# A change to a kernel

A Trainium2 kernel in Tile for eight cores. Each change is traced through the code before it is run; then its result is given, and at the end why.

## The inputs

From the reference program:

~~~python
kernel_name = 'mk_xattn_ffn_d1_seqx_r4_a0ad05'
~~~

The reference program's inputs, by name, type and shape, before any split over the cores:

~~~text
x: bfloat16 [4, 1024, 256]
ctx_1024: bfloat16 [4, 77, 256]
L0_xattn_Wq: bfloat16 [256, 256]
L0_xattn_Wkv: bfloat16 [256, 512]
L0_xattn_Wout: bfloat16 [256, 256]
L0_xattn_bout: bfloat16 [256]
L0_ffn_w_fc: bfloat16 [1024, 256]
L0_ffn_b_fc: bfloat16 [1024]
L0_ffn_w_proj: bfloat16 [256, 1024]
L0_ffn_b_proj: bfloat16 [256]
~~~

## The kernel

This version passes the check below. Parts that the changes do not touch are left out, as marked.

~~~python
import concourse.bass as bass
from concourse import mybir
F32 = mybir.dt.float32
BF = mybir.dt.bfloat16
F16 = mybir.dt.float16
I32 = mybir.dt.int32
ALU = mybir.AluOpType
ACTF = mybir.ActivationFunctionType
AX = mybir.AxisListType
N_CTX = 77
EPS = 1e-5
TINY = 2.0 ** -126
LOGIT_BOUND = 60.0
EARLY = 2
BIAS1 = {'v1': 88, 'v3': -11, 'flag': 50, 'stat3': 26, 'post2': 49, 'v00': 117, 'stat2': 32, 'vc': 37, '': 37, 'x0': 31, 'v0': 62, 'fc1': 96, 'unit': 26, 'fc0': -8, 'sq': 42, 'sums': -22, 'v2': 140, 'head1': 31, 'head3': 13, 'post1': 15, 'weights': 47, 'head2': 42, 'gelu': -6, 'post0': 44}
BIAS2 = {'sums': 40, 'ffn0': 36, 'last': 57, 'ffn2': 24, 'unit': 34, 'ffn1': 28}
NEG = -1e30
def input_shard_spec():
    batch = ("core_a", "core_b")
    every = ("core_a", "core_b", "hbm")
    return {
        "x": (batch, None, None),
        "ctx_1024": (batch, None, None),
        "L0_ffn_w_fc": (every, None),
        "L0_ffn_w_proj": (None, every),
    }
class Op:
    def __init__(self, eng, dur, fn, deps, key, alloc, free):
        self.eng, self.dur, self.fn, self.deps, self.key = eng, dur, fn, list(deps), key
        self.alloc, self.free, self.start, self.after = alloc, free, None, None
class Graph:
    SLOTS = {"m": 3, "s": 2, "o": 1, "p": 4, "pp": 2}
    LOOKAHEAD = 0.12
    def __init__(self):
        self.ops, self.tag = [], ""
    def add(self, eng, dur, fn, deps=(), key=0.0, alloc=None, free=None):
        op = Op(eng, dur, fn, [d for d in deps if d is not None], key, alloc, free)
        op.tag = self.tag
        self.ops.append(op)
        return op
    def chain(self, parts, deps, key, alloc=None):
        a = None
        for dur, fn in parts:
            a = self.add("PE", dur, fn, [*deps, a] if a is None else [a], key, alloc)
            alloc = None
        return a
    def emit_plain(self):
        for op in self.ops:
            op.fn()
    def rank(self, hints, bias):
        after = {id(op): [] for op in self.ops}
        for op in self.ops:
            for d in [*op.deps, op.after]:
                if d is not None and id(d) in after:
                    after[id(d)].append(op)
        for a, b in hints:
            after[id(a)].append(b)
        tail = {}
        def walk(op):
            if id(op) not in tail:
                tail[id(op)] = op.dur + max((walk(n) + (0.2 if n.eng != op.eng else 0.0) for n in after[id(op)]), default=0.0)
            return tail[id(op)]
        for op in self.ops:
            op.key = -walk(op) - bias.get(op.tag, 0.0)
    def emit(self, busy=None, held=None, filler=None):
# ... lines 66 to 70 left out
        todo = list(self.ops)
        own = {"ACT": 0.1, "DVE": 0.13, "POOL": 0.1}
        order = []
        while todo:
# ... lines 75 to 102 left out
        order.sort(key=lambda op: op.start)
# ... lines 104 to 115 left out
def kernel(tc, ins, outs):
# ... lines 117 to 120 left out
    GROUPS = [list(range(8))]
    vec, act, pool, pe, sync = nc.vector, nc.scalar, nc.gpsimd, nc.tensor, nc.sync
    consts = tc.tile_pool(name="consts", bufs=1)
    work = tc.tile_pool(name="work", bufs=3)
    pbuf = tc.tile_pool(name="pbuf", bufs=4)
    psS = tc.tile_pool(name="psS", bufs=2, space=bass.MemoryType.PSUM)
    psO = tc.tile_pool(name="psO", bufs=1, space=bass.MemoryType.PSUM)
    psM = tc.tile_pool(name="psM", bufs=3, space=bass.MemoryType.PSUM)
    with consts as cp, work as wp, pbuf as pp, psS as sp, psO as op_, psM as mp:
        def ctile(shape, dt, name):
            return cp.tile(shape, dt, name=name)
        def stile():
            return sp.tile([128, 2, 512], F32, name="s")
# ... lines 134 to 168 left out
        wk0 = ctile([128, 2, 16, 32], BF, "wk0")
# ... lines 170 to 175 left out
        kT = ctile([128, 4, 9 * 128], BF, "kT")
        xT = ctile([128, 2, 8 * 128], F16, "xT")
        cT = ctile([128, 2, 128], BF, "cT")
# ... lines 179 to 182 left out
        NPART = 2
        ppart = [ctile([128, 16, 128], BF, f"ppart{i}") for i in range(NPART)]
        zind = ctile([128, 92], BF, "zind")
        pm = ctile([128, 65], BF, "pm")
# ... lines 187 to 201 left out
        flag = ctile([1, 1], I32, "flag")
        pscr = [ctile([128, 8, 128], BF, f"pscr{i}") for i in range(2)]
        xTv = xT[:].rearrange("p k (t m two) -> p k t m two", t=8, two=2)
        def rstd_act(dst, var, bias):
            act.activation(dst, var, ACTF.Ln, bias=bias)
            act.activation(dst, dst, ACTF.Exp, scale=-0.5)
        def stats(t0, t1):
            st = wp.tile([128, 8, 6], F32, name="st1")
            for t in range(t0, t1):
                vec.bn_stats(st[:, t, :], xk[:, t, :])
            for t in range(t0, t1):
                vec.bn_aggr(mv1[:, t, :], st[:, t, :])
        def trans_x(ps, t):
            for k in range(2):
                for i in range(2):
                    pe.matmul(ps[:, k, 128 * i:128 * i + 128], xk[:, t + i, 128 * k:128 * k + 128], diag[:, t + i, :],
                              start=k == 0 and i == 0, stop=k == 1 and i == 1, skip_group_check=True)
        def x_evac(ps, t, k0, k1):
            vec.tensor_scalar(xT[:, k0:k1, 128 * t:128 * t + 256], ps[:, k0:k1], 60000.0, -60000.0, ALU.min, ALU.max)
        def center(ps, src):
            for k in range(2):
                for kk in range(2):
                    pe.matmul(ps[:, k, :], (Cd if k == kk else Co)[:], src(kk), start=kk == 0, stop=kk == 1)
        def mk_diag(t0, t1):
            for t in range(t0, t1):
                vec.tensor_scalar_mul(diag[:, t, :], ident[:], scl[:, t:t + 1])
        def k_evac(eng, ps, g, t):
            eng(kT[:, g:g + 2, 128 * (t + 1):128 * (t + 3)], ps)
        def q_mm(ps, c, g):
            for k in range(2):
                pe.matmul(ps, wqp[:, k, 4 * g:4 * g + 4, :], xTv[:, k, 2 * c:2 * c + 2, :, bass.ds(par_pe, 1)],
                          start=k == 0, stop=k == 1)
        def k_mm(ps, g, t):
            for k in range(2):
                pe.matmul(ps, wkp[:, k, 4 * g:4 * g + 4, :], xT[:, k, 128 * t:128 * t + 256], start=k == 0, stop=k == 1)
        def v_mm(ps, s):
            for k in range(2):
                if s == 0:
                    pe.matmul(ps, cT[:, k, :], wk_d[:, k, 256:512], start=k == 0, stop=k == 1)
                else:
                    pe.matmul(ps, xT[:, k, 128 * (s - 1):128 * s], wvc[:, k, :], start=k == 0, stop=k == 1)
        def v_evac(ps, s0, s1):
            act.copy(vaug[:, s0:s1, :, 0:16], ps.rearrange("p s (h d) -> p s h d", h=16))
        def scatter_q(c, engs):
            qv = qz[c][:].rearrange("p (g hh) q -> p g hh q", hh=4)
            for hh in range(4):
                if engs[hh]:
                    engs[hh](qv[32 * hh:32 * hh + 32, :, hh, :], qT[32 * hh:32 * hh + 32, c, :, :])
        def units(c):
            slots = {0: ["p", 1, 0], 3: ["p", 7, 0, 1, 2, 3, 4, 5, 6]}.get(c) or list(range(2 * c + 2)) + ["p"]
            if c == 0:
                slots = [1, "p", 0]
            r = []
            for s in slots:
                if s == "p":
                    r.append((c, "part", 0, 2 * c + 2))
                else:
                    r += [(c, "full", gp, s) for gp in range(2)]
            return r
        def do_s(u, ps):
            c, kind, gp, s = u
            for b in range(2):
                if kind == "full":
                    g = 2 * gp + b
                    pe.matmul(ps[:, b, :], kT[:, g, 128 * s:128 * s + 128], qz[c][:, 4 * g:4 * g + 4, :], start=True, stop=True)
                else:
                    for i in range(2):
                        g = 2 * b + i
                        pe.matmul(ps[:, b, 256 * i:256 * i + 256], kT[:, g, 128 * s:128 * s + 128],
                                  qz[c][:, 4 * g:4 * g + 4, 64:128], start=i == 0, stop=i == 1, skip_group_check=True)
        npart = [0]
        def do_exp(u, ps, pt=None):
            c, kind, gp, s = u
            if kind == "part":
                pt = ppart[npart[0] % NPART]
                npart[0] += 1
                act.activation(pt[:, :, 64:128], ps[:].rearrange("p b (h q) -> p (b h) q", h=8), ACTF.Exp, scale=0.25)
            else:
                if pt is None:
                    pt = pp.tile([128, 8, 128], BF, name="p")
                act.activation(pt[:].rearrange("p h q -> p (h q)"), ps[:].rearrange("p b n -> p (b n)"), ACTF.Exp, scale=0.25)
            return pt
        def do_mask(u, pt):
            c, kind, gp, s = u
            if kind == "part":
                vec.tensor_mul(pt[:, :, 64:128], pt[:, :, 64:128], mask[:])
            elif s == 2 * c + 1:
                vec.tensor_mul(pt[:, :, 0:64], pt[:, :, 0:64], mask[:, 0:8, :])
        def do_pv(u, pt, O, first):
            c, kind, gp, s = u
            rows = N_CTX if s == 0 else 128
            nh, h0 = (16, 0) if kind == "part" else (8, 8 * gp)
            for i in range(nh):
                pe.matmul(O[:, h0 + i, :], pt[0:rows, i, :], vaug[0:rows, s, h0 + i, :], start=first and i == 0,
                          stop=kind == "part", skip_group_check=True)
        def quant_max(src, nblk, tag):
            am = wp.tile([128, nblk], F32, name=f"{tag}_am")
            m = wp.tile([128, nblk], BF, name=f"{tag}_m")
            vec.tensor_reduce(am[:], src.rearrange("p (b i) -> p b i", i=32), AX.X, ALU.max, apply_absolute_value=True)
            vec.tensor_single_scalar(am[:].bitcast(I32), am[:].bitcast(I32), 0x7F800000, ALU.bitwise_and)
            vec.tensor_scalar(m[:], am[:], TINY, 24.0, ALU.max, ALU.mult)
            return m[:].unsqueeze(2).broadcast_to([128, nblk, 32])
        def blk(ap):
            return ap.rearrange("p (b i) -> p b i", i=32)
        def quant_free(src, dst, nblk, tag):
            m = quant_max(src, nblk, tag)
            vec.tensor_tensor(blk(dst), blk(src), m, ALU.add)
            vec.tensor_tensor(blk(dst), blk(dst), m, ALU.subtract)
        def mtile(shape, dt):
            return mp.tile(shape, dt, name="m")
        T = {}
        def put(name, tile):
            T[name] = tile
            return tile
        def b_head(G, tp, key, kl, rst, qz_ready, sc_eng):
            t, c = 2 * tp, tp
            n = f"h{tp}"
            vc, pc = vec.tensor_copy, pool.tensor_copy
            bank = "o" if tp == 1 else "m"
            dg = G.add("DVE", 0.33, lambda: mk_diag(t, t + 2), [rst], key) if tp > 1 else None
            o = G.add("PE", 0.27, lambda: trans_x(put(n + "x", (op_ if tp == 1 else mp).tile([128, 2, 256], F32, name=bank)), t),
                      [dg], key=key, alloc=bank)
            ex = G.add("DVE", 0.6, lambda: x_evac(T[n + "x"], t, 0, 2), [o], key, free=bank)
            def qmm(g):
                if g == 0:
                    put(n + "q", mtile([128, 4, 128], F32))
                for i in range(g, g + 2):
                    q_mm(T[n + "q"][:, i, :], c, i)
            qm = G.chain([(0.28, lambda g=g: qmm(g)) for g in (0, 2)], [ex], kl, "m")
            qe = G.add("DVE", 0.6, lambda: vc(qT[:, c], T[n + "q"][:]), [qm], kl, free="m")
            if sc_eng == "DVE":
                sc = [G.add("DVE", 0.8, lambda: scatter_q(c, [vc] * 4), [qe, qz_ready], kl)]
            else:
                sc = [G.add("DVE", 0.4, lambda: scatter_q(c, [vc, vc, None, None]), [qe, qz_ready], kl),
                      G.add("POOL", 1.1, lambda: scatter_q(c, [None, None, pc, pc]), [qe, qz_ready], kl)]
            ke = []
            for gp in range(2):
                def kmm(b, gp=gp):
                    if b == 0:
                        put(f"{n}k{gp}", mtile([128, 2, 256], F32))
                    k_mm(T[f"{n}k{gp}"][:, b, :], 2 * gp + b, t)
                km = G.chain([(0.27, lambda b=b, kmm=kmm: kmm(b)) for b in range(2)], [ex], kl, "m")
                ke.append(G.add("DVE", 0.6, lambda gp=gp: k_evac(vc, T[f"{n}k{gp}"][:], 2 * gp, t), [km], kl, free="m"))
            return ex, ke, sc, qe
        def b_v(G, t, key, deps):
            n = f"v{t}"
            def mm(i):
                if i == 0:
                    put(n, mtile([128, 2, 256], F32))
                v_mm(T[n][:, i, :], t + 1 + i)
            o = G.chain([(0.27, lambda i=i: mm(i)) for i in range(2)], deps, key, "m")
            return G.add("ACT", 0.48, lambda: v_evac(T[n][:], t + 1, t + 3), [o], key, free="m")
        def b_post(G, c, key, deps, okey, split=None):
            n = f"p{c}"
            halves = split or [(0, 16, deps)]
            def o1(h0, h1):
                if h0 == 0:
                    put(n + "rs", wp.tile([128, 16], F32, name="rs"))
                    put(n + "at", wp.tile([128, 16, 16], BF, name="at"))
                vec.reciprocal(T[n + "rs"][:, h0:h1], Os[c][:, h0:h1, 16])
            def o2(h0, h1):
                vec.tensor_mul(T[n + "at"][:, h0:h1], Os[c][:, h0:h1, 0:16],
                               T[n + "rs"][:, h0:h1].unsqueeze(2).broadcast_to([128, h1 - h0, 16]))
            def o3():
                tp = put(n + "t", mtile([128, 2, 128], BF))
                atf = T[n + "at"][:].rearrange("p h d -> p (h d)")
                for k in range(2):
                    pe.transpose(tp[:, k, :], atf[:, 128 * k:128 * k + 128], ident[:])
            def o4():
                vec.tensor_copy(put(n + "aT", wp.tile([128, 2, 128], BF, name="aT"))[:], T[n + "t"][:])
            def o5():
                yp = put(n + "y", mtile([128, 256], F32))
                for k in range(2):
                    pe.matmul(yp[:], T[n + "aT"][:, k, :], wo[:, k, :], start=k == 0, stop=k == 1)
            def o6():
                vec.tensor_add(put(n + "x", wp.tile([128, 256], F32, name="x1"))[:], T[n + "y"][:], xb[:, c, :])
            def o7():
                pool.tensor_add(x1b[:, c, :], T[n + "x"][:], bp_b[:])
            def o8():
                vec.bn_stats(put(n + "st", wp.tile([128, 6], F32, name="st2"))[:], T[n + "x"][:])
            def o9():
                vec.bn_aggr(put(n + "mv", wp.tile([128, 2], F32, name="mv2"))[:], T[n + "st"][:])
            def o10():
                y2 = put(n + "r", wp.tile([128, 1], F32, name="y2"))
                pool.tensor_scalar_add(y2[:], T[n + "mv"][:, 1:2], EPS)
                pool.tensor_tensor(y2[:], y2[:], half_t[:], ALU.pow)
            def o11():
                xn2 = put(n + "xn", wp.tile([128, 256], F32, name="xn2"))
                vec.tensor_scalar(xn2[:], T[n + "x"][:], T[n + "mv"][:, 0:1], T[n + "r"][:], ALU.subtract, ALU.mult)
            def o13():
                put(n + "q", wp.tile([128, 256], BF, name="t2"))
            def o14():
                tp = put(n + "u", mtile([128, 2, 128], BF))
                for k in range(2):
                    pe.transpose(tp[:, k, :], T[n + "q"][:, 128 * k:128 * k + 128], ident[:])
            def o15():
                vec.tensor_copy(xqT[:, :, 128 * c:128 * c + 128], T[n + "u"][:])
            done = []
            for h0, h1, d in halves:
                a = G.add("DVE", 0.1, lambda h0=h0, h1=h1: o1(h0, h1), d, okey)
                done.append(G.add("DVE", 0.07 + (h1 - h0) / 60, lambda h0=h0, h1=h1: o2(h0, h1), [a], okey, free="o" if h1 == 16 else None))
            B[f"free_o{c}"] = done[-1]
            a = G.add("PE", 0.14, o3, done, key, alloc="m")
            a = G.add("DVE", 0.2, o4, [a], key, free="m")
            a = G.add("PE", 0.27, o5, [a], key, alloc="m")
            a = G.add("DVE", 0.34, o6, [a, B.get(f"xb{c}")], key, free="m")
            B[f"x1b{c}"] = G.add("POOL", 0.63, o7, [a], key + 2)
            a = G.add("DVE", 0.34, o8, [a], key)
            a = G.add("DVE", 0.08, o9, [a], key)
            a = G.add("POOL", 0.7, o10, [a], key)
            a = G.add("DVE", 0.33, o11, [a], key)
            mo, a = b_quant(G, n + "z", lambda: T[n + "xn"][:], lambda: T[n + "q"][:], 8, key, [a], "DVE",
                            (lambda: pm[:, 0:64].rearrange("p (two b) -> p two b", two=2)[:, :, 0:8], lambda: pm[:, 0:8]) if split else
                            (lambda: cached([128, 8], BF, n + "zm")[:], lambda: cache[n + "zm"][:]), pre=o13, sub=not split)
            a = G.add("PE", 0.14, o14, [a], key, alloc="m")
            a = G.add("DVE", 0.2, o15, [a], key, free="m")
            return [a, b_turn(G, n + "mT", pm, pmT, 65, key, [mo], "ACT")] if split else [a]
        cache = {}
        def cached(shape, dt, name):
            if name not in cache:
                cache[name] = ctile(shape, dt, name)
            return cache[name]
        def b_quant(G, n, src, dst, nblk, key, deps, add_eng, m, pre=None, sub=False):
            w = nblk * 32
            fill, use = m
            def mb():
                return use().unsqueeze(2).broadcast_to([128, nblk, 32])
            def q1():
                if pre:
                    pre()
                vec.tensor_reduce(cached([128, nblk], F32, n + "am")[:], blk(src()), AX.X, ALU.max, apply_absolute_value=True)
            def q2():
                am = cache[n + "am"][:].bitcast(I32)
                vec.tensor_single_scalar(am, am, 0x7F800000, ALU.bitwise_and)
            def q3():
                o = fill()
                am = cache[n + "am"][:]
                if len(o.shape) == 3:
                    am = am.unsqueeze(1).broadcast_to(list(o.shape))
                vec.tensor_scalar(o, am, TINY, 24.0, ALU.max, ALU.mult)
            def q4():
                (vec if add_eng == "DVE" else pool).tensor_tensor(blk(dst()), blk(src()), mb(), ALU.add)
            a = G.add("DVE", 0.07 + w / 960, q1, deps, key)
            a = G.add("DVE", 0.08, q2, [a], key)
            b = a = G.add("DVE", 0.08, q3, [a], key)
            a = G.add(add_eng, 0.07 + w / 960 if add_eng == "DVE" else 0.05 + w / 485, q4, [a], key)
            if sub:
                a = G.add("DVE", 0.07 + w / 960, lambda: vec.tensor_tensor(blk(dst()), blk(dst()), mb(), ALU.subtract), [a], key)
            return b, a
        def b_turn(G, n, src, dst, rows, key, deps, eng="DVE"):
            def tr():
                pe.transpose(put(n, mtile([rows, 128], BF))[:], src[:], ident[:])
            o = G.add("PE", 0.1, tr, deps, key, alloc="m")
            return G.add(eng, 0.2, lambda: (vec.tensor_copy if eng == "DVE" else act.copy)(dst[:], T[n][:]), [o], key, free="m")
        def b_fc(G, c, key, deps):
            r = []
            for hf in range(2):
                def mm(i, hf=hf):
                    if i == 1:
                        put(f"f{c}{hf}", mtile([128, 512], F32))
                    fc_mm(T[f"f{c}{hf}"][:], c, hf, i, i == 1)
                def ev(hf=hf):
                    hs = slice(512 * hf, 512 * hf + 512)
                    vec.tensor_tensor(hb[:, c, hs], T[f"f{c}{hf}"][:], bfc_b[:, hs], ALU.add)
                o = G.chain([(0.27, lambda i=i, mm=mm: mm(i)) for i in (1, 2)], deps, key, "m")
                r.append(G.add("DVE", 0.6, ev, [o], key, free="m"))
            return r
        def b_weights(G, key):
            srcs = (lambda: wfc_d[:], lambda: wpj_d[:].rearrange("p a k -> p (a k)"))
            qs = []
            for i in range(2):
                qs.append(b_quant(G, f"w{i}", srcs[i], lambda i=i: T[f"wq{i}"][:], 8, key, (), "POOL",
                                  (lambda i=i: cached([128, 8], BF, f"wm{i}")[:], lambda i=i: cache[f"wm{i}"][:]),
                                  pre=lambda i=i: put(f"wq{i}", wp.tile([128, 256], BF, name=f"wq{i}")), sub=True)[1])
            def tr():
                ps = put("wt", mtile([128, 4, 128], BF))
                for k in range(2):
                    pe.transpose(ps[:, k, :], T["wq0"][:, 128 * k:128 * k + 128], ident[:])
                    pe.transpose(ps[:, 2 + k, :], T["wq1"][:, 128 * k:128 * k + 128], ident[:])
            def ev():
                vec.tensor_copy(put("wm", ctile([128, 512], BF, "wmine"))[:], T["wt"][:].rearrange("p a n -> p (a n)"))
            def comm():
                with tc.collective(replica_groups=GROUPS, shared_outs=[wT[:]], sems=1) as cc:
                    cc.remote_dma_broadcast_einops(wT[:], T["wm"][:], remote_sem=cc.sems[0], repeat="R p f -> S p R f")
                    cc.wait_inc(cc.sems[0], 16, acquire=[wT[:]])
# ... lines 487 to 490 left out
        def neg_hi(dst, ps):
            vec.tensor_scalar_mul(dst[0:64], ps, -1.0)
        def neg_lo(dst, ps):
            vec.scalar_tensor_tensor(dst[32:64], ps[32:64], -1.0, dst[32:64], ALU.mult, ALU.subtract)
        def b_sums_fc(G, key):
            for hf in range(2):
                def mm(k, hf=hf):
                    if k == 0:
                        put(f"bs{hf}", mtile([64, 512], F32))
                    pe.matmul(T[f"bs{hf}"][:], zind[:, 28 - 4 * k:92 - 4 * k], wT[:, 4 * hf:4 * hf + 4, 128 * k:128 * k + 128],
                              start=k == 0, stop=k == 1)
                sl = slice(512 * hf, 512 * hf + 512)
                a = G.chain([(0.27, lambda k=k, mm=mm: mm(k)) for k in range(2)], (), key, "m")
                a = G.add("DVE", 0.6, lambda hf=hf, sl=sl: neg_hi(Bfc[:, sl], T[f"bs{hf}"][:]), [a], key)
                B[f"Bfc{hf}"] = G.add("DVE", 0.6, lambda hf=hf, sl=sl: neg_lo(Bfc[:, sl], T[f"bs{hf}"][:]), [a], key, free="m")
        def b_sums_pj(G, key, deps):
            def mp_(r0):
                if r0 == 0:
                    put("bsp", mtile([64, 256], F32))
                for r in (r0, r0 + 1):
                    pe.matmul(T["bsp"][:], zind[:, 28 - 4 * r:92 - 4 * r], wT[:, r, 256:512], start=r == 0, stop=r == 7)
            a = G.chain([(0.27, lambda r=r: mp_(r)) for r in range(0, 8, 2)], deps, key, "m")
            a = G.add("DVE", 0.34, lambda: neg_hi(Bpj[:], T["bsp"][:]), [a], key)
            B["Bpj"] = G.add("DVE", 0.34, lambda: neg_lo(Bpj[:], T["bsp"][:]), [a], key, free="m")
        def fc_mm(ps, c, hf, i, first=False):
            if i == 0:
                pe.matmul(ps, pmT[:], Bfc[:, 512 * hf:512 * hf + 512], start=True, stop=False)
            else:
                pe.matmul(ps, xqT[:, i - 1, 128 * c:128 * c + 128], wT[:, 4 * hf:4 * hf + 4, 128 * (i - 1):128 * i],
                          start=first, stop=i == 2)
        def trans_h(ps, c, j0, j1):
            for j in range(j0, j1):
                pe.transpose(ps[:, j - j0, :], hq[:, c, 128 * j:128 * j + 128], ident[:])
        def proj_mm(ps, c, j0, j1):
            for j in range(j0, j1):
                pe.matmul(ps[:], hqT[:, c, j, :], wT[:, j, 256:512], start=False, stop=j == 7)
        def gather(c):
            with tc.collective(replica_groups=GROUPS, shared_outs=[eo[c][:]], sems=1) as cc:
                cc.remote_dma_broadcast_einops(eo[c][:], ob[:, c, :], remote_sem=cc.sems[0], repeat="R p f -> S p R f")
                cc.wait_inc(cc.sems[0], 16, acquire=[eo[c][:]])
            sync.dma_start(out=out[:, 256 * c:256 * c + 256, :].rearrange("b (p two) d -> p b two d", two=2),
                           in_=eo[c][:].rearrange("p (b two) d -> p b two d", two=2))
        def b_ffn2(G, c, key, deps, tail=False):
            tr, mos = [], []
            for hf in range(2):
# ... lines 536 to 541 left out
                o = G.add("PE", 0.27, lambda hf=hf: trans_h(put(f"t{c}{hf}", mtile([128, 4, 128], BF)), c, 4 * hf, 4 * hf + 4),
                          [q], key, alloc="m")
                def ev(j0, j1, fn, hf=hf):
                    return lambda: fn(hqT[:, c, 4 * hf + j0:4 * hf + j1], T[f"t{c}{hf}"][:, j0:j1])
                if not tail:
                    tr.append([G.add("ACT", 0.48, ev(0, 4, act.copy), [o], key, free="m") if c >= EARLY else
                               G.add("DVE", 0.34, ev(0, 4, vec.tensor_copy), [o], key, free="m")])
                else:
                    tr.append([G.add("ACT", 0.3, ev(0, 2, act.copy), [o], key),
                               G.add("DVE", 0.2, ev(2, 4, vec.tensor_copy), [o], key, free="m")])
            mo = b_turn(G, f"gmT{c}", gm[c], gmT[c], 64, key, mos, "ACT" if c >= EARLY else "DVE")
            def corr():
                pe.matmul(put(f"o{c}", mtile([128, 256], F32))[:], gmT[c][:], Bpj[:], start=True, stop=False)
            p = G.add("PE", 0.13, corr, [mo], key, alloc="m")
            p1 = p
            for j in range(0, 8, 2):
                p1 = G.add("PE", 0.27, lambda j=j: proj_mm(T[f"o{c}"], c, j, j + 2), [*tr[j // 4], p1], key)
            o = G.add("DVE", 0.34, lambda: vec.tensor_add(ob[:, c, :], T[f"o{c}"][:], x1b[:, c, :]),
                      [p1, B.get(f"x1b{c}")], key, free="m")
            o = G.add("POOL", 0.3, lambda: gather(c), [o], key)
            o = G.add("DMA", 1.5, lambda: None, [o], key)
            o = G.add(f"LINK{c}", 1.4, lambda: None, [o], key)
            o = B[f"out{c}"] = G.add("DMA", 1.6, lambda: None, [o], key)
            return o
        sqk = ctile([128, 4, 9 * 128], BF, "sqk")
        sqq = ctile([128, 4, 4, 128], BF, "sqq")
        kq = ctile([128, 32], BF, "kq")
        def b_flag(G, key, deps):
            def mm(g):
                if g == 0:
                    put("fl", mtile([128, 13, 16], F32))
                ps = T["fl"]
                for s in range(9):
                    pe.matmul(ps[:, s, 4 * g:4 * g + 4], sqk[:, g, 128 * s:128 * s + 128], ind[:],
                              start=True, stop=True, skip_group_check=True)
                for c in range(4):
                    pe.matmul(ps[:, 9 + c, 4 * g:4 * g + 4], sqq[:, c, g, :], ind[:],
                              start=True, stop=True, skip_group_check=True)
            def red():
                ps = T["fl"]
                vec.tensor_reduce(kq[:, 16:32], ps[:, 9:13, :].rearrange("p c h -> p h c"), AX.X, ALU.max)
                vec.tensor_reduce(kq[:, 0:16], ps[:, 0:9, :].rearrange("p s h -> p h s"), AX.X, ALU.max)
            def f1():
                vec.tensor_reduce(put("m32", wp.tile([32, 1], F32, name="m32"))[:], T["flt"][:], AX.X, ALU.max)
            def f2():
                vec.transpose(put("row", wp.tile([32, 32], F32, name="row"))[:], T["m32"][:].broadcast_to([32, 32]))
            def f3():
                vec.tensor_mul(put("pr", wp.tile([1, 16], F32, name="pr"))[:], T["row"][0:1, 0:16], T["row"][0:1, 16:32])
            def f4():
                vec.tensor_reduce(put("pm", wp.tile([1, 1], F32, name="pm"))[:], T["pr"][:], AX.X, ALU.max)
            def f5():
                vec.tensor_single_scalar(flag[:], T["pm"][:], 16.0 * LOGIT_BOUND * LOGIT_BOUND, ALU.is_le)
            a = None
            for g in range(4):
                a = G.add("PE", 0.34, lambda g=g: mm(g), [a, *deps], key, alloc="m" if g == 0 else None)
            a = G.add("DVE", 0.36, red, [a], key, free="m")
            a = G.add("PE", 0.1, lambda: pe.transpose(put("flt", mtile([32, 128], BF))[:], kq[:], ident[:]), [a], key, alloc="m")
            a = G.add("DVE", 0.2, f1, [a], key, free="m")
            for f in (f2, f3, f4, f5):
                a = G.add("DVE", 0.1, f, [a], key)
            return a
        seq = [u for c in range(4) for u in units(c)]
        starts = [0, 5, 14, 27, 44]
        S, Os, P, B = {}, {}, {}, {}
        def b_unit(G, i, s_deps, pv_deps, key_off=0.0, with_pv=True):
            u = seq[i]
            c, kind, gp, s = u
            if i not in S:
                def fs():
                    S[i] = stile()
                    do_s(u, S[i])
                B[f"S{i}"] = G.add("PE", 0.53, fs, s_deps, i + key_off, alloc="s")
                B[f"S{i}"].after = B.get(f"S{i - 1}")
            ptag = "pp" if kind == "part" else "p"
            e = G.add("ACT", 0.91, lambda: P.update({i: do_exp(u, S[i])}), [B.get(f"S{i}")],
                      i + key_off, alloc=ptag, free="s")
            e.after = B.get(f"E{i - 1}")
            B[f"E{i}"] = e
            if kind == "part" or s == 2 * c + 1:
                e = G.add("DVE", 0.6 if kind == "part" else 0.34, lambda: do_mask(u, P[i]), [e, B.get("mask")], i + 0.6 + key_off)
            def pv():
                if i == starts[c]:
                    Os[c] = op_.tile([128, 16, 17], F32, name="o")
                do_pv(u, P[i], Os[c], i == starts[c])
            if not with_pv:
                return None
            B[f"V{i}"] = G.add("PE", 0.4 if kind == "part" else 0.2, pv, [e, B.get(f"V{i - 1}"), *pv_deps], i + 2.3 + key_off,
                               alloc="o" if i == starts[c] else None, free=ptag)
            return B[f"V{i}"]
        act.preload_act_table_set("natural_log_exp_and_others")
        with tc.manual_schedule():
            par_pe = pe.partition_id() % 2
            vec.memset(warm[:].bitcast(F32), 0.0)
            pool.memset(ident[:], 1.0)
            pool.affine_select(out=ident[:], in_=ident[:], pattern=[[1, 128]], compare_op=ALU.is_equal,
                               fill=0.0, base=0, channel_multiplier=-1)
            vec.memset(Co[:], -1.0 / 256)
            vec.memset(eps_t[:], EPS)
            vec.memset(half_t[:], -0.5)
            pool.tensor_scalar_add(Cd[:], ident[:], -1.0 / 256)
            pool.memset(wqp[:].rearrange("p a h d -> p (a h d)").bitcast(F32), 0.0)
            pool.memset(wkp[:].rearrange("p a h d -> p (a h d)").bitcast(F32), 0.0)
            pool.memset(cT[:, :, N_CTX:128], 0.0)
            pool.memset(wk0[:].rearrange("p a h d -> p (a h d)").bitcast(F32), 0.0)
            for k in range(2):
                pool.tensor_copy(wk0[:, k, :, 0:16], wk_d[:, k, 0:256].rearrange("p (h d) -> p h d", h=16))
            vec.memset(qz[0][:].rearrange("p h q -> p (h q)").bitcast(F32), 0.0)
            wps = op_.tile([128, 512], F32, name="o")
            def warmup(n):
                for _ in range(n):
                    pe.matmul(wps[:], warm[:, 0:128], warm[:], start=True, stop=True)
            warmup(5)
            stats(0, 2)
            rstd_act(scl[:, 0:2], mv1[:, 0:2, 1], eps_t[:])
            mk_diag(0, 2)
            psA = mtile([128, 256], F32)
            for k in range(2):
                pe.matmul(psA[:], Co[:], wq_d[:, k, :], start=k == 0, stop=k == 1)
            vec.tensor_tensor(wqp[:, :, :, 0:16], wq_d[:].rearrange("p k (h d) -> p k h d", d=16),
                              psA[:].rearrange("p (h d) -> p h d", d=16).unsqueeze(1).broadcast_to([128, 2, 16, 16]), ALU.add)
            warmup(1)
            psB = mtile([128, 2, 256], F32)
            center(psB, lambda k: wk_d[:, k, 0:256])
            jk = wp.tile([128, 256], BF, name="jk")
            sm = wp.tile([128, 2], F32, name="sm")
            sq = wp.tile([128, 2], F32, name="sq")
            def sums(t):
                act.activation(jk[:], xk[:, 2 + t, :], ACTF.Identity, scale=1.0 / 256, accum_out=sm[:, t:t + 1])
                act.activation(jk[:], xk[:, 2 + t, :], ACTF.Square, scale=1.0 / 16, accum_out=sq[:, t:t + 1])
            sums(0)
            sums(1)
            vec.tensor_mul(sm[:], sm[:], sm[:])
            vec.tensor_sub(sq[:], sq[:], sm[:])
            act.copy(wkp[:, :, :, 0:16], psB[:].rearrange("p k (h d) -> p k h d", d=16))
            xps = mtile([128, 2, 256], F32)
            trans_x(xps, 0)
# ... lines 678 to 680 left out
            for k in range(2):
                pe.transpose(psC[:, k, 0:N_CTX], ctx_sb[0:N_CTX, 128 * k:128 * k + 128], ident[0:N_CTX, 0:N_CTX])
            act.copy(cT[:, :, 0:N_CTX], psC[:, :, 0:N_CTX])
            rstd_act(scl[:, 2:4], sq[:], eps_t[:])
            mk_diag(2, 4)
            qz0 = qz[0][:].rearrange("p (g hh) q -> p g hh q", hh=4)
# ... lines 687 to 689 left out
            G = Graph()
# ... lines 691 to 695 left out
            def zero_f32(ap):
                return lambda: pool.memset(ap, 0.0)
            def qz_flat(c):
                return qz[c][:].rearrange("p h q -> p (h q)").bitcast(F32)
            B["mask"] = G.add("POOL", 0.98, lambda: pool.tensor_copy(
                mask[:], mask2[:, bass.ds(par_pool, 1), :].broadcast_to([128, 16, 64])), key=-9)
            B["pp0"] = G.add("POOL", 0.46, zero_f32(ppart[0][:, :, 0:64].bitcast(F32)), key=-7)
            B["qz1"] = G.add("POOL", 0.89, zero_f32(qz_flat(1)), key=-6)
            B["ones"] = G.add("POOL", 0.64, lambda: pool.memset(vaug[:, :, :, 16:17], 1.0), key=-5)
            B["pp1"] = G.add("POOL", 0.46, zero_f32(ppart[1][:, :, 0:64].bitcast(F32)), key=-4)
            B["qz2"] = G.add("POOL", 0.89, zero_f32(qz_flat(2)), key=3)
            B["qz3"] = G.add("POOL", 0.89, zero_f32(qz_flat(3)), key=10)
            for c in range(4):
                B[f"xb{c}"] = G.add("POOL", 0.63, lambda c=c: pool.tensor_add(xb[:, c, :], xq[:, c, :], bo_b[:]), key=2 + 6 * c)
            def misc():
                pool.memset(ind[:], 1.0)
                pool.affine_select(out=ind[:], in_=ind[:], pattern=[[-32, 4]], compare_op=ALU.is_ge,
                                   fill=0.0, base=0, channel_multiplier=1)
                pool.affine_select(out=ind[:], in_=ind[:], pattern=[[32, 4]], compare_op=ALU.is_ge,
                                   fill=0.0, base=31, channel_multiplier=-1)
                pool.memset(zind[:], 0.0)
                for z in (28, 60):
                    pool.tensor_copy(zind[:, z:z + 4], ind[:])
                pool.memset(pm[:], 0.0)
                pool.memset(pm[:, 64:65], 1.0)
            B["misc"] = G.add("POOL", 1.0, misc, key=9)
            def sc0(eng, ps, gp, hhs):
                for hh in hhs:
                    r = slice(32 * hh, 32 * hh + 32)
                    eng(qz0[r, 2 * gp:2 * gp + 2, hh, :], ps[r])
            def k0mm(gp, b):
                if b == 0:
                    put(f"k0{gp}", mtile([128, 2, 256], F32))
                k_mm(T[f"k0{gp}"][:, b, :], 2 * gp + b, 0)
            def q0mm():
                ps = put("q01", mtile([128, 2, 128], F32))
                for b in range(2):
                    q_mm(ps[:, b, :], 0, 2 + b)
            ready0 = [[], []]
            o = G.add("ACT", 1.06, lambda: sc0(act.copy, psQ, 0, range(4)), [], -20, free="m")
            ready0[0].append(o)
            o = G.chain([(0.22, lambda b=b: k0mm(0, b)) for b in range(2)], [], -20, "m")
            ready0[0].append(G.add("DVE", 0.6, lambda: k_evac(vec.tensor_copy, T["k00"][:], 0, 0), [o], -20, free="m"))
            q1 = G.add("PE", 0.22, q0mm, [], -19, alloc="m")
            o = G.add("ACT", 0.53, lambda: sc0(act.copy, T["q01"], 1, (0, 1)), [q1], -19)
            ready0[1].append(G.add("DVE", 0.67, lambda: sc0(vec.tensor_copy, T["q01"], 1, (2, 3)), [o], -18, free="m"))
            o = G.chain([(0.22, lambda b=b: k0mm(1, b)) for b in range(2)], [], -18, "m")
            ready0[1].append(G.add("DVE", 0.6, lambda: k_evac(vec.tensor_copy, T["k01"][:], 2, 0), [o], -18, free="m"))
            G.tag = "vc"
            def vcen():
                center(put("vc", mtile([128, 2, 256], F32)), lambda k: wk_d[:, k, 256:512])
            o = G.add("PE", 0.53, vcen, [], 1.8, alloc="m")
            wv = G.add("ACT", 0.48, lambda: act.copy(wvc[:], T["vc"][:]), [o], 2.2, free="m")
            G.tag = "x0"
            def xk0():
                ps = put("x0", mtile([128, 4, 128], F32))
                for g in range(4):
                    for k in range(2):
                        pe.matmul(ps[:, g, :], wk0[:, k, 4 * g:4 * g + 4, :], cT[:, k, :], start=k == 0, stop=k == 1)
            o = G.add("PE", 0.53, xk0, (), 1.1, alloc="m")
            k0o = G.add("ACT", 0.48, lambda: act.copy(kT[:, :, 0:128], T["x0"][:]), [o], 1.1, free="m")
            G.tag = "v0"
            vv = {0: b_v(G, 0, 2.8, [wv, B["ones"]])}
            G.tag = "v00"
            def v00():
                v_mm(put("v00", mtile([128, 1, 256], F32))[:, 0], 0)
            o = G.add("PE", 0.27, v00, [B["ones"]], 2, alloc="m")
            v00o = G.add("ACT", 0.36, lambda: v_evac(T["v00"][:], 0, 1), [o], 3, free="m")
            heads = {}
            keys = {1: (-4, -3, 4), 2: (4, 6, 11), 3: (15, 17, 23)}
            for tp in (1, 2, 3):
                k0, k1, kv = keys[tp]
                G.tag = f"stat{tp}"
                if tp == 1:
                    rst = None
                else:
                    st = [G.add("DVE", 0.85, lambda t=2 * tp: stats(t, t + 2), (), k0)]
                    rst = G.add("ACT", 0.42, lambda t=2 * tp: rstd_act(scl[:, t:t + 2], mv1[:, t:t + 2, 1], eps_t[:]), st, k0)
                G.tag = f"head{tp}"
                heads[tp] = b_head(G, tp, k0, k1, rst, B[f"qz{tp}"], "POOL" if tp == 1 else "DVE")
                G.tag = f"v{tp}"
                vv[tp] = b_v(G, 2 * tp, kv, [wv, heads[tp][0]])
            G.tag = "sq"
            sqs = []
            for c in range(4):
                def fsq(c=c):
                    if c == 0:
                        pool.tensor_mul(sqk[:, :, 0:128], kT[:, :, 0:128], kT[:, :, 0:128])
                    pool.tensor_mul(sqk[:, :, 128 * (2 * c + 1):128 * (2 * c + 3)], kT[:, :, 128 * (2 * c + 1):128 * (2 * c + 3)],
                                    kT[:, :, 128 * (2 * c + 1):128 * (2 * c + 3)])
                sqs.append(G.add("POOL", 2.1 + (1.1 if c == 0 else 0), fsq, heads[c][1] if c else (), 24))
                if c == 0:
                    for hh in range(4):
                        r = slice(32 * hh, 32 * hh + 32)
                        sqs.append(G.add("POOL", 1.1, lambda r=r, hh=hh: pool.tensor_mul(
                            sqq[r, 0], qz0[r, :, hh, :], qz0[r, :, hh, :])))
                else:
                    sqs.append(G.add("POOL", 1.1, lambda c=c: pool.tensor_mul(sqq[:, c], qT[:, c], qT[:, c]), [heads[c][3]]))
            G.tag = "flag"
            B["flag"] = b_flag(G, 29, [*sqs, B["misc"]])
            G.tag = "weights"
            wready = b_weights(G, 6)
            FENCE = starts[3] + 9
            for i in range(FENCE):
                c, kind, gp, s = seq[i]
                sd, pd = [], [v00o if s == 0 else vv[(s - 1) // 2]]
                sd += heads[c][2] if c else ready0[gp] + (ready0[1] if kind == "part" else [])
                if s == 0:
                    sd.append(k0o)
                if s > 2:
                    h = heads[(s - 1) // 2]
                    sd += h[1] if kind == "part" else [h[1][gp]]
                if kind == "part":
                    pd.append(B[f"pp{c % 2}"])
                G.tag = "unit"
                last = b_unit(G, i, sd, pd, with_pv=i < FENCE - 2)
                if i + 1 == starts[c + 1] and c < 3:
                    G.tag = f"post{c}"
                    B[f"x{c}"] = b_post(G, c, 0, [last], 0)
                    if c < EARLY:
                        G.tag = f"fc{c}"
# ... lines 817 to 823 left out
            for c in range(3):
                hints.append((B[f"free_o{c}"], B[f"V{starts[c + 1]}"]))
            G.tag = "sums"
            b_sums_pj(G, 0, [wready, B["misc"]])
            G.tag = "gelu"
            o = G.add("ACT", 1.3, lambda: act.preload_act_table_set("gelu_and_others"), [B[f"E{FENCE - 1}"]], 100)
            for c in range(EARLY):
                o = G.add("ACT", 0.91, lambda c=c: act.activation(hb[:, c], hb[:, c], ACTF.Gelu), [o, *B[f"fc{c}"]], 100 + c)
            G.add("ACT", 1.3, lambda: act.preload_act_table_set("natural_log_exp_and_others"), [o], 110)
            G.rank(hints, BIAS1)
            G.emit(busy={"DVE": 0.2, "ACT": 0.2, "POOL": 0.2}, held={"m": 1})
        rv = nc.values_load(flag[0:1, 0:1], min_val=0, max_val=1)
        with tc.If(rv == 0):
            with tc.manual_schedule():
                W0, W1 = S[FENCE - 2], S[FENCE - 1]
                onec = wp.tile([128, 1], F32, name="onec")
                dm2 = wp.tile([128, 2, 256], BF, name="dm2")
                dm = wp.tile([128, 256], BF, name="dm")
                mpad = wp.tile([128, 4, 128], BF, name="mpad")
                vec.tensor_reduce(onec[:], ident[:].rearrange("p (a b) -> p a b", b=32)[:, :, 16], AX.X, ALU.add)
                pool.memset(dm2[:], 0.0)
                for pr in range(2):
# ... lines 846 to 850 left out
                for c in range(4):
                    mx = wp.tile([128, 16, 2], F32, name="mx")
# ... lines 853 to 869 left out
                    mm = wp.tile([128, 16], F32, name="mm")
# ... lines 871 to 879 left out
                O = Os[3]
                for c in range(4):
                    for n, u in enumerate(units(c)[:FENCE - starts[c]]):
                        W = (W0, W1)[n % 2]
# ... lines 884 to 889 left out
                    if c < 3:
                        Os[c] = O
                        H = Graph()
# ... lines 893 to 899 left out
        with tc.manual_schedule():
            G = Graph()
# ... lines 902 to 907 left out
            for i in (FENCE - 2, FENCE - 1):
                def pv(i=i):
                    do_pv(seq[i], P[i], Os[3], False)
                B[f"V{i}"] = G.add("PE", 0.2, pv, [B.get(f"V{i - 1}")], free="p")
# ... lines 912 to 924 left out
            for hf in range(2):
                def fm(hf=hf):
                    put(f"fps{hf}", stile()[:, 0, :] if hf == 0 else op_.tile([128, 512], F32, name="o")[:])
                    fc_mm(T[f"fps{hf}"], 3, hf, 0)
# ... lines 929 to 937 left out
            def filler():
                if "fill" not in T:
                    put("fill", stile())
                pe.matmul(T["fill"][:, 0, 0:256], warm[:, 0:128], warm[:, 0:256], start=True, stop=True)
# ... lines 942 to 952 left out
~~~

## The check

Each version is built for the chip and then run in the instruction-level simulator with its race detector on. The run must end, and the outputs must be finite and agree with the reference within bounds. A version can fail by a data race, a semaphore race, a deadlock, NaN or inf, wrong values, a read of memory that it has not written, or a refusal by the build. The simulator fills memory that was never written with NaN and refuses most reads of bytes that still belong to an earlier tile. Tile gives a tile its slot at its first write; tiles of one tag take their slots in the order in which the code first writes them, while other ready work may be reordered; a deadlock over slots is found when the kernel is built.

## Change 1, to the kernel above

~~~diff
--- before.py
+++ after.py
@@ -12,8 +12,8 @@
 TINY = 2.0 ** -126
 LOGIT_BOUND = 60.0
 EARLY = 2
-BIAS1 = {'v1': 88, 'v3': -11, 'flag': 50, 'stat3': 26, 'post2': 49, 'v00': 117, 'stat2': 32, 'vc': 37, '': 37, 'x0': 31, 'v0': 62, 'fc1': 96, 'unit': 26, 'fc0': -8, 'sq': 42, 'sums': -22, 'v2': 140, 'head1': 31, 'head3': 13, 'post1': 15, 'weights': 47, 'head2': 42, 'gelu': -6, 'post0': 44}
-BIAS2 = {'sums': 40, 'ffn0': 36, 'last': 57, 'ffn2': 24, 'unit': 34, 'ffn1': 28}
+BIAS1 = {'x0': -4, 'unit3': 24, 'sums': -1, 'head1k': 10, 'head3q': 4, 'fc0': 15, 'post0': 8, 'weights': -1, 'v1': 15, 'unit0': -8, 'post1': 4, 'head3': 2, 'stat3': -4, 'head2q': 15}
+BIAS2 = {'sums': 40,'ffn0': 36,'last': 57,'ffn2': 24,'unit': 34,'ffn1': 28}
 NEG = -1e30
 def input_shard_spec():
     batch = ("core_a", "core_b")
@@ -327,6 +327,7 @@
                     put(n + "q", mtile([128, 4, 128], F32))
                 for i in range(g, g + 2):
                     q_mm(T[n + "q"][:, i, :], c, i)
+            G.tag = f"head{tp}q"
             qm = G.chain([(0.28, lambda g=g: qmm(g)) for g in (0, 2)], [ex], kl, "m")
             qe = G.add("DVE", 0.6, lambda: vc(qT[:, c], T[n + "q"][:]), [qm], kl, free="m")
             if sc_eng == "DVE":
@@ -335,13 +336,15 @@
                 sc = [G.add("DVE", 0.4, lambda: scatter_q(c, [vc, vc, None, None]), [qe, qz_ready], kl),
                       G.add("POOL", 1.1, lambda: scatter_q(c, [None, None, pc, pc]), [qe, qz_ready], kl)]
             ke = []
+            G.tag = f"head{tp}k"
             for gp in range(2):
                 def kmm(b, gp=gp):
                     if b == 0:
                         put(f"{n}k{gp}", mtile([128, 2, 256], F32))
                     k_mm(T[f"{n}k{gp}"][:, b, :], 2 * gp + b, t)
                 km = G.chain([(0.27, lambda b=b, kmm=kmm: kmm(b)) for b in range(2)], [ex], kl, "m")
-                ke.append(G.add("DVE", 0.6, lambda gp=gp: k_evac(vc, T[f"{n}k{gp}"][:], 2 * gp, t), [km], kl, free="m"))
+                ke.append(G.add("ACT" if tp == 1 else "DVE", 0.48 if tp == 1 else 0.6, lambda gp=gp: k_evac(
+                    act.copy if tp == 1 else vc, T[f"{n}k{gp}"][:], 2 * gp, t), [km], kl, free="m"))
             return ex, ke, sc, qe
         def b_v(G, t, key, deps):
             n = f"v{t}"
@@ -386,10 +389,29 @@
                 pool.tensor_scalar_add(y2[:], T[n + "mv"][:, 1:2], EPS)
                 pool.tensor_tensor(y2[:], y2[:], half_t[:], ALU.pow)
             def o11():
-                xn2 = put(n + "xn", wp.tile([128, 256], F32, name="xn2"))
-                vec.tensor_scalar(xn2[:], T[n + "x"][:], T[n + "mv"][:, 0:1], T[n + "r"][:], ALU.subtract, ALU.mult)
-            def o13():
-                put(n + "q", wp.tile([128, 256], BF, name="t2"))
+                xc = put(n + "xc", wp.tile([128, 256], F32, name="xc"))
+                vec.tensor_scalar_sub(xc[:], T[n + "x"][:], T[n + "mv"][:, 0:1])
+            def o12():
+                vec.tensor_reduce(cached([128, 8], F32, n + "xa")[:], blk(T[n + "xc"][:]), AX.X, ALU.max, apply_absolute_value=True)
+            def z1():
+                vec.tensor_scalar_mul(cached([128, 8], F32, n + "za")[:], cache[n + "xa"][:], T[n + "r"][:])
+            def z2():
+                am = cache[n + "za"][:].bitcast(I32)
+                vec.tensor_single_scalar(am, am, 0x7F800000, ALU.bitwise_and)
+            def z3():
+                if split:
+                    o = pm[:, 0:64].rearrange("p (two b) -> p two b", two=2)[:, :, 0:8]
+                    vec.tensor_scalar(o, cache[n + "za"][:].unsqueeze(1).broadcast_to([128, 2, 8]), TINY, 24.0, ALU.max, ALU.mult)
+                else:
+                    vec.tensor_scalar(cached([128, 8], BF, n + "zm")[:], cache[n + "za"][:], TINY, 24.0, ALU.max, ALU.mult)
+            def zm():
+                return (pm[:, 0:8] if split else cache[n + "zm"][:]).unsqueeze(2).broadcast_to([128, 8, 32])
+            def z4():
+                q = put(n + "q", wp.tile([128, 256], BF, name="t2"))
+                vec.scalar_tensor_tensor(blk(q[:]), blk(T[n + "xc"][:]), T[n + "r"][:], zm(), ALU.mult, ALU.add)
+            def z5():
+                q = T[n + "q"][:]
+                vec.tensor_tensor(blk(q), blk(q), zm(), ALU.subtract)
             def o14():
                 tp = put(n + "u", mtile([128, 2, 128], BF))
                 for k in range(2):
@@ -408,11 +430,16 @@
             B[f"x1b{c}"] = G.add("POOL", 0.63, o7, [a], key + 2)
             a = G.add("DVE", 0.34, o8, [a], key)
             a = G.add("DVE", 0.08, o9, [a], key)
-            a = G.add("POOL", 0.7, o10, [a], key)
-            a = G.add("DVE", 0.33, o11, [a], key)
-            mo, a = b_quant(G, n + "z", lambda: T[n + "xn"][:], lambda: T[n + "q"][:], 8, key, [a], "DVE",
-                            (lambda: pm[:, 0:64].rearrange("p (two b) -> p two b", two=2)[:, :, 0:8], lambda: pm[:, 0:8]) if split else
-                            (lambda: cached([128, 8], BF, n + "zm")[:], lambda: cache[n + "zm"][:]), pre=o13, sub=not split)
+            st = a
+            r = G.add("POOL", 0.7, o10, [st], key)
+            a = G.add("DVE", 0.33, o11, [st], key)
+            a = G.add("DVE", 0.34, o12, [a], key)
+            a = G.add("DVE", 0.08, z1, [a, r], key)
+            a = G.add("DVE", 0.08, z2, [a], key)
+            mo = a = G.add("DVE", 0.08, z3, [a], key)
+            a = G.add("DVE", 0.34, z4, [a], key)
+            if not split:
+                a = G.add("DVE", 0.34, z5, [a], key)
             a = G.add("PE", 0.14, o14, [a], key, alloc="m")
             a = G.add("DVE", 0.2, o15, [a], key, free="m")
             return [a, b_turn(G, n + "mT", pm, pmT, 65, key, [mo], "ACT")] if split else [a]
@@ -606,6 +633,7 @@
         def b_unit(G, i, s_deps, pv_deps, key_off=0.0, with_pv=True):
             u = seq[i]
             c, kind, gp, s = u
+            G.tag = f"unit{c}"
             if i not in S:
                 def fs():
                     S[i] = stile()
@@ -625,6 +653,7 @@
                 do_pv(u, P[i], Os[c], i == starts[c])
             if not with_pv:
                 return None
+            G.tag = f"pv{c}"
             B[f"V{i}"] = G.add("PE", 0.4 if kind == "part" else 0.2, pv, [e, B.get(f"V{i - 1}"), *pv_deps], i + 2.3 + key_off,
                                alloc="o" if i == starts[c] else None, free=ptag)
             return B[f"V{i}"]
@@ -642,6 +671,7 @@
             pool.memset(wqp[:].rearrange("p a h d -> p (a h d)").bitcast(F32), 0.0)
             pool.memset(wkp[:].rearrange("p a h d -> p (a h d)").bitcast(F32), 0.0)
             pool.memset(cT[:, :, N_CTX:128], 0.0)
+            pool.memset(kT[:, :, N_CTX:128], 0.0)
             pool.memset(wk0[:].rearrange("p a h d -> p (a h d)").bitcast(F32), 0.0)
             for k in range(2):
                 pool.tensor_copy(wk0[:, k, :, 0:16], wk_d[:, k, 0:256].rearrange("p (h d) -> p h d", h=16))
@@ -751,9 +781,9 @@
                 ps = put("x0", mtile([128, 4, 128], F32))
                 for g in range(4):
                     for k in range(2):
-                        pe.matmul(ps[:, g, :], wk0[:, k, 4 * g:4 * g + 4, :], cT[:, k, :], start=k == 0, stop=k == 1)
-            o = G.add("PE", 0.53, xk0, (), 1.1, alloc="m")
-            k0o = G.add("ACT", 0.48, lambda: act.copy(kT[:, :, 0:128], T["x0"][:]), [o], 1.1, free="m")
+                        pe.matmul(ps[:, g, 0:N_CTX], wk0[:, k, 4 * g:4 * g + 4, :], cT[:, k, 0:N_CTX], start=k == 0, stop=k == 1)
+            o = G.add("PE", 0.33, xk0, (), 1.1, alloc="m")
+            k0o = G.add("ACT", 0.31, lambda: act.copy(kT[:, :, 0:N_CTX], T["x0"][:, :, 0:N_CTX]), [o], 1.1, free="m")
             G.tag = "v0"
             vv = {0: b_v(G, 0, 2.8, [wv, B["ones"]])}
             G.tag = "v00"
@@ -783,7 +813,7 @@
                         pool.tensor_mul(sqk[:, :, 0:128], kT[:, :, 0:128], kT[:, :, 0:128])
                     pool.tensor_mul(sqk[:, :, 128 * (2 * c + 1):128 * (2 * c + 3)], kT[:, :, 128 * (2 * c + 1):128 * (2 * c + 3)],
                                     kT[:, :, 128 * (2 * c + 1):128 * (2 * c + 3)])
-                sqs.append(G.add("POOL", 2.1 + (1.1 if c == 0 else 0), fsq, heads[c][1] if c else (), 24))
+                sqs.append(G.add("POOL", 2.1 + (1.1 if c == 0 else 0), fsq, heads[c][1] if c else [k0o], 24))
                 if c == 0:
                     for hh in range(4):
                         r = slice(32 * hh, 32 * hh + 32)
~~~

### Trace

1. The diff, hunk by hunk.
 - BIAS1 gets new tags and values; BIAS2 only loses spaces.
 - `b_head` sets tags `head{tp}q` and `head{tp}k`. For tp == 1 the two k evacuations (PSUM tag "m" to `kT`) move from DVE to ACT.
 - `b_post` replaces `xn2` and its `b_quant` call by `o11`, `o12`, `z1` to `z5`. Work tag "xc" replaces "xn2"; new const tiles are `p{c}xa` and `p{c}za`, while `p{c}zm` and `pm` keep their roles.
 - `b_unit` sets tags `unit{c}` and `pv{c}`.
 - A Pool memset clears `kT[:, :, 77:128]`.
 - `xk0` and its evacuation shrink to 77 columns.
 - `fsq` for c = 0 gains the dependency `k0o`.

2. Biases and tags. `op.key = -walk(op) - bias.get(op.tag, 0.0)` gives an absent tag 0, so no lookup fails. The keys only rank ready operations, yet emission order is program order for Tile, so a read that lacks a Graph edge could be emitted before its write. Such places need a look: step 3 for `kT`, step 4 for `qz0`. In the second graph, operations built through `b_unit` get bias 0 instead of 34; that affects priority only. The body of `emit` is partly left out. What prints shows slot limits in `SLOTS`, `alloc` and `free`, with a final sort by start.

3. Can `fsq` at c = 0 be emitted before its data? It reads `kT[:, :, 0:128]` and `kT[:, :, 128:384]`. The first block is written by the memset and `k0o`, now an edge. The second is written by `k_evac(..., T["k00"][:], 0, 0)` and `k_evac(..., T["k01"][:], 2, 0)`, which write columns 128 to 383 and have no edge to `fsq`. If it ran first, it would read unwritten NaN.
 Order by rank: `units(0)` has slots [1, "p", 0]. Units 0 and 1 are (full, gp 0 and 1, s = 1), unit 2 is the part, and units 3 and 4 use s = 0. The k00 and k01 chains feed S0 to S2; `xk0` feeds S3. The k chains thus have the longer tail, and `x0` carries -4 besides. PE therefore prefers k01 over `xk0`, and `k0o` follows both chains on PE.
 On POOL, `fsq` has only the flag chain behind it. The mask, the ppart and qz memsets, the ones and the `xb` adds feed units and posts, and sum to about 0.98+0.46+0.89+0.64+0.46+0.89+0.89+2.5 = 7.7 µs of work ready from the start. The removed "sq" bias of 42 stood against 37 for ''; both are now 0, so sq sinks by 5 against them. The evacuation of k01 needs a few microseconds at most. The estimate puts it well before `fsq`, and the new edge only delays `fsq` further.

4. The sqq multiplies for c = 0 read `qz0` with no edge. `qz[0]` is memset wholly in the prologue, so no byte is unwritten. An early emission would square zeros and weaken the flag, but the same POOL queue estimate places them late. This remains an ordering by priority rather than by edge.

5. Does the zero padding of `kT` hold? Before, `cT[:, :, 77:128]` was zero, so `xk0` produced zeros in columns 77 to 127. Now `pool.memset(kT[:, :, N_CTX:128], 0.0)` writes exactly those in all four groups, and `act.copy(kT[:, :, 0:N_CTX], ...)` writes the rest. Together they fill 0 to 127; `do_s` at s = 0 and `fsq` read that range. Nothing else printed writes those columns. The memset is in the prologue, ahead of every reader, and its start at byte 154 is aligned for bf16.

6. PSUM of `xk0`. The tile [128, 4, 128] F32 is 2048 bytes, one bank. For g = 0, k = 0 starts and k = 1 accumulates; g = 1 then clears the bits of the whole bank, but group 0 is finished. The PSUM page of the Trainium skill says `first_mm` clears bits, not data, so group 0's sums survive; g = 3 ends alike. Columns 77 to 127 stay unwritten, and the read is `T["x0"][:, :, 0:N_CTX]`, which skips them. Moving shape [128, 77] fits output [128, 77].

7. The ACT evacuation for head 1. `act.copy(kT[:, g:g+2, 384:640], ps)`, with t = 2, reads [128, 2, 256] F32 and writes bf16 SBUF; ACT may read PSUM. The operation still has `free="m"` and is the tile's only reader. Its PSUM input comes from `km`, two links. By its graph edges ACT does not wait on itself in a cycle: `km` has an edge only from `ex`, which is DVE after PE. Copy lies in every table set according to the ScalarE page of the Trainium skill, so a table switch does not matter. Late binding is handled by `gp=gp`; `tp`, `n` and `t` are per call.

8. `b_post` values and legality. `o11` writes xc = x - mean. `o12` takes the block maximum of |xc|; `z1` multiplies by r > 0. Rounding is monotone, so max|xc|·r equals the maximum of the products. `z2` masks exponent bits; `z3` forms m = 24·max(., TINY) in bf16. `z4` computes (xc·r) + m and writes bf16, the same sum that `q4` wrote before. `z5` subtracts in the unsplit case. For a split, `pm[:, 0:64]` viewed as [128, 2, 32] and cut to 8 takes a broadcast [128, 2, 8], and `zm` reads `pm[:, 0:8]`, written by `z3` just before. The shapes are [128, 8, 32] throughout; r is a [128, 1] F32 scalar; all is SBUF and starts at partition 0.

9. Order and names there. `o11` depends on `st` (o9), which gives mv; `z1` waits on `[a, r]`, so T[n + "r"] exists before `z1` and `z4`. `mo` is z3, so `b_turn` reads a filled pm. Keys `p0xa`, `p0za`, `p0zm` do not meet `w0am` or `wm0`. The helper `cached` makes each tile at its writer: xa in `o12`, za in `z1`, both before reads. In `z4`, T[n + "q"] is put before `o14`. Work tags "xc" and "y2" have three slots; post 3 takes over post 0's, whose last readers are operations of a finished post. `o13` is gone and nothing in the printed lines names it or "xn".

10. DVE neighbours z1, z2 and z3 pass a small statistic straight on. The Vector page of the Trainium skill warns that a same-engine read-after-write needs a semaphore; these are ordinary Tile tiles, tracked by access, and Tile emits the waits. Space: xc replaces xn2 at equal size, and the const tiles grow by four of 32 bytes; the total cannot be formed.

11. Slots. Could an "m" owner wait for another "m" tile in the new graph? The changed owners, x0 and the head 1 k tiles, are freed by ACT operations whose graph edges come from their own matmuls only. Tag "o" is shared by head 1's x tile and Os[0]. If V0 came first, units 0 to 4 need only s = 0, 1, 2, so post 0 frees it without head 1. No cycle follows from these edges in either order. The gelu preload still follows `E{FENCE - 1}`, and each E follows its predecessor.

12. Weighing. No certain fault was met. The riskiest access is `fsq` at c = 0 reading `kT` 128 to 383 without an edge; the rank line `op.key = -walk(op) - ...` and the long POOL queue of step 3 make it late. The new hole in `kT` is closed by `pool.memset(kT[:, :, N_CTX:128], 0.0)`. The forecast is a pass, with the remaining risk in the unseen lines and the new emission order.

Verdict before the run: it passes the check (chance of passing: 85 in 100).

### Result

The version passed the check.

## Why change 1 passed

A near version read memory that it had not written, or went out of bounds:

~~~text
concourse.bass_interp.WorkerFailure: Worker process crashed during simulation: 1 (exit code 1), 2 (exit code 1), 3 (exit code 1), 4 (exit code 1), 5 (exit code 1), 6 (exit code 1), 7 (exit code 1), 8 (exit code 1)
Worker 1 raised RuntimeError: Attempt to read data for sbuf tensor kT_156 (id: 34) accessed memory that's partially uninitialized
(The other workers' errors are in this exception's `raised`, and on stderr.)
~~~

From that version to this one:

~~~diff
--- before.py
+++ after.py
@@ -814,5 +814,5 @@
                     pool.tensor_mul(sqk[:, :, 128 * (2 * c + 1):128 * (2 * c + 3)], kT[:, :, 128 * (2 * c + 1):128 * (2 * c + 3)],
                                     kT[:, :, 128 * (2 * c + 1):128 * (2 * c + 3)])
-                sqs.append(G.add("POOL", 2.1 + (1.1 if c == 0 else 0), fsq, heads[c][1] if c else (), 24))
+                sqs.append(G.add("POOL", 2.1 + (1.1 if c == 0 else 0), fsq, heads[c][1] if c else [k0o], 24))
                 if c == 0:
                     for hh in range(4):
~~~

The weakest point is `fsq` at c = 0. It squares `kT[:, :, 0:128]`, and columns 0 to 76 get their data only from `k0o`, `act.copy(kT[:, :, 0:N_CTX], ...)`. `emit` sorts by `op.start`, so without an edge only priorities and estimated times place that read, and Tile cannot wait for a write that the code emits later. The near version has `()` there, and the run stopped with "kT_156 ... partially uninitialized".

The differing line pins the cause: with `[k0o]` the run passes. Every other printed read of `kT` in this graph waits for its writers through `s_deps`, the `after` chain or `heads[c][1]`, so the read that failed is the one in `fsq` at c = 0, emitted too early. That it was the first block, columns 0 to 76 beside the 77 to 127 that the new memset had filled, is inferred; the message names no columns.

The kernel before the change also had `()`. What protected it was its emission order under the old `BIAS1`, not an edge. The change drops the `sq`, `vc`, `v0` and `v00` entries, cuts `x0` from 31 to -4 and adds ACT evacuations for head 1; which of these moved the order is not printed.

The second read, columns 128 to 383 from k00 and k01, still has no edge; order held it in this run. The rule that a read is judged against the writes emitted before it is drawn from how the code emits its operations; the message does not state it.

On a chip. No chip run of this version is shown, and a pass in the simulator leaves that open.

The trace in hindsight. The forecast was right, and step 3 found the deciding read, but its reason is partly wrong. Step 3: "The estimate puts it well before `fsq`, and the new edge only delays `fsq` further". The second half is false: in the near run, without that edge, a `kT` read came too early, so the edge decides. The first half, about the evacuation of k01, is not tested by that run. Step 12 repeats this: "the long POOL queue of step 3 make it late"; the queue sum of about 7.7 µs recounts correctly, but the queue did not make `fsq` late enough in the near version. Step 3 also places all four `xb` adds ahead of `fsq`, yet post 3 is not in the first graph, so in the printed lines `xb3` has no successor there and `walk` gives it 0.63, against 3.2 plus the flag chain for `fsq`. Step 4 rests on the same estimate; the passing run does not settle it, since `qz0` is memset and early squares of zeros would only weaken the flag. Step 2 on the second graph, and step 3 on order, rest partly on left-out lines of `emit`. The result settles slots in step 11 and, for this emission order, that the squares of `kT` follow its writes.

To carry over. When priorities are retuned in a kernel that sorts its operations by estimated start, list for each read the writers of all its bytes and check that each is emitted ahead of the graph or is reached through graph edges or the `after` chain; an estimate of a busy queue does not replace that.
